# A change to a kernel

A Trainium2 kernel in Tile. Each change is traced through the code before it is run; then its result is given, and at the end why.

## The inputs

From the reference program:

~~~python
kernel_name = 'mk_conv_preact_d2_conv_nhwc768_6fa7ff'
def setup_inputs(seed: int = 0):
    np.random.seed(seed)
    _w = jnp.asarray
    def _rec_inputs():
        import jax
        import jax.numpy as jnp
        _gk = jax.random.key(seed)
        x = -0.0005963 + 1.001 * jax.random.normal(jax.random.fold_in(_gk, 1), (4, 32, 32, 768), jnp.float32)
        return x
    x = _rec_inputs()
    def _L0_conv_setup():
        import jax, jax.numpy as jnp
        import numpy as np
        NUM_HEADS = 12
        def _get_rel_pos(size: int, rel_pos: jnp.ndarray) -> jnp.ndarray:
            coords = jnp.arange(size)[:, None] - jnp.arange(size)[None, :] + (size - 1)
            return rel_pos[coords]
        key = jax.random.key(seed)
        ks = jax.random.split(key, 6)
        C = 768
        hd = C // NUM_HEADS
        H = W = 32
        x = jax.random.normal(ks[0], (4, H, W, C), dtype=jnp.float32)
        Wqkv = jax.random.normal(ks[1], (C, 3 * C), dtype=jnp.float32) * 0.02
        Wproj = jax.random.normal(ks[2], (C, C), dtype=jnp.float32) * 0.02
        bproj = jax.random.normal(ks[3], (C,), dtype=jnp.float32) * 0.02
        rel_pos_h = jax.random.normal(ks[4], (2 * H - 1, hd), dtype=jnp.float32) * 0.02
        rel_pos_w = jax.random.normal(ks[5], (2 * W - 1, hd), dtype=jnp.float32) * 0.02
        return {'x': x, 'Wqkv': Wqkv, 'Wproj': Wproj, 'bproj': bproj, 'rel_pos_h': rel_pos_h, 'rel_pos_w': rel_pos_w}
    _L0_conv_all = _L0_conv_setup()
    _L0_conv_in = {k: v for k, v in _L0_conv_all.items() if k in ('Wqkv', 'Wproj', 'bproj', 'rel_pos_h', 'rel_pos_w', )}
    del _L0_conv_all
    def _L1_conv_setup():
        import jax, jax.numpy as jnp
        import numpy as np
        NUM_HEADS = 12
        def _rel_index(size):
            return jnp.arange(size)[:, None] - jnp.arange(size)[None, :] + (size - 1)
        key = jax.random.key(seed)
        ks = jax.random.split(key, 7)
        B, H, W, C = (192, 14, 14, 768)
        d = C // NUM_HEADS
        L = 2 * 14 - 1
        return {'x': jax.random.normal(ks[0], (B, H, W, C), dtype=jnp.float32), 'qkv_w': jax.random.normal(ks[1], (3 * C, C), dtype=jnp.float32) * 0.02, 'qkv_b': jax.random.normal(ks[2], (3 * C,), dtype=jnp.float32) * 0.02, 'proj_w': jax.random.normal(ks[3], (C, C), dtype=jnp.float32) * 0.02, 'proj_b': jax.random.normal(ks[4], (C,), dtype=jnp.float32) * 0.02, 'rel_pos_h': jax.random.normal(ks[5], (L, d), dtype=jnp.float32) * 0.02, 'rel_pos_w': jax.random.normal(ks[6], (L, d), dtype=jnp.float32) * 0.02}
    _L1_conv_all = _L1_conv_setup()
    _L1_conv_in = {k: v for k, v in _L1_conv_all.items() if k in ('qkv_w', 'qkv_b', 'proj_w', 'proj_b', 'rel_pos_h', 'rel_pos_w', )}
    del _L1_conv_all
    return {
        "x": x,
        "L0_conv_Wqkv": _L0_conv_in["Wqkv"],
        "L0_conv_Wproj": _L0_conv_in["Wproj"],
        "L0_conv_bproj": _L0_conv_in["bproj"],
        "L0_conv_rel_pos_h": _L0_conv_in["rel_pos_h"],
        "L0_conv_rel_pos_w": _L0_conv_in["rel_pos_w"],
        "L1_conv_qkv_w": _L1_conv_in["qkv_w"],
        "L1_conv_qkv_b": _L1_conv_in["qkv_b"],
        "L1_conv_proj_w": _L1_conv_in["proj_w"],
        "L1_conv_proj_b": _L1_conv_in["proj_b"],
        "L1_conv_rel_pos_h": _L1_conv_in["rel_pos_h"],
        "L1_conv_rel_pos_w": _L1_conv_in["rel_pos_w"],
    }
~~~

## The kernel

This version passes the check below.

~~~python
from contextlib import ExitStack
import concourse.bass as bass
import concourse.tile as tile
from concourse import mybir
from concourse._compat import with_exitstack
FP = mybir.dt.float32
AF = mybir.ActivationFunctionType
ALU = mybir.AluOpType
ENGINES = {getattr(mybir.EngineType, e) for e in ("PE", "DVE", "Activation", "Pool", "SP")}
P = 128
B, HW, C = 4, 32, 768
S = HW * HW
NH, D = 12, 64
NC = C // P
NT = S // P
NG, GS = 32, C // 32
EPS = 1e-5
SCALE = D ** -0.5
HALF = 512
LAYERS = 2
NP = NH // 2
FULL = 2 * HW - 1
BIG = 3.0e38
NB = NC // 2
WIDE = HW + 4
ROWS = (slice(0, D), slice(D, P))
UNITS = 35
@with_exitstack
def attention_blocks(ctx: ExitStack, tc: tile.TileContext, a: dict, out: bass.AP):
    nc = tc.nc
    PSUM = bass.MemoryType.PSUM
    const = ctx.enter_context(tc.tile_pool(name="const", bufs=1))
    wpool = ctx.enter_context(tc.tile_pool(name="weights", bufs=1))
    wopool = ctx.enter_context(tc.tile_pool(name="wo", bufs=4))
    upool = ctx.enter_context(tc.tile_pool(name="unit", bufs=UNITS))
    qkpool = ctx.enter_context(tc.tile_pool(name="qk", bufs=2))
    vpool = ctx.enter_context(tc.tile_pool(name="v", bufs=3))
    scpool = ctx.enter_context(tc.tile_pool(name="sc", bufs=6))
    tmppool = ctx.enter_context(tc.tile_pool(name="tmp", bufs=1))
    tbpool = ctx.enter_context(tc.tile_pool(name="tb", bufs=2))
    ptpool = ctx.enter_context(tc.tile_pool(name="pt", bufs=2))
    relpool = ctx.enter_context(tc.tile_pool(name="rel", bufs=3))
    spool = ctx.enter_context(tc.tile_pool(name="sums", bufs=NC // 2))
    small = ctx.enter_context(tc.tile_pool(name="small", bufs=4))
    dram = ctx.enter_context(tc.tile_pool(name="scratch", bufs=1, space=bass.MemoryType.DRAM))
    dram4 = ctx.enter_context(tc.tile_pool(name="scratch4", bufs=5, space=bass.MemoryType.DRAM))
    dram2 = ctx.enter_context(tc.tile_pool(name="scratch2", bufs=2, space=bass.MemoryType.DRAM))
    ps_s = ctx.enter_context(tc.tile_pool(name="ps_s", bufs=2, space=PSUM))
    ps_m = ctx.enter_context(tc.tile_pool(name="ps_m", bufs=2, space=PSUM))
    mid = [dram.tile([C, S], FP, tag=f"mid{b}", name=f"mid{b}") for b in range(B)]
    srcs = [[a["x"][b] for b in range(B)], mid]
    dsts = [mid, [out[b] for b in range(B)]]
    images = [(l, b) for l in range(LAYERS) for b in range(B)]
    NI = len(images)
    NPAIR = NI * NP
    def unit(name):
        return upool.tile([P, HALF], FP, tag="u", name=name)
    xn_of = {im: [[None] * NC, [None] * NC] for im in range(NI)}
    w_of, wv_of, wo_of = {}, {}, {}
    def chunk(rows, c):
        return rows.rearrange("(p c) s -> p c s", c=NC)[:, c, :]
    def load_x(im, c, h):
        l, b = images[im]
        xn_of[im][h][c] = unit(f"xn_{im}_{c}_{h}")
        load_half(xn_of[im][h][c], l, b, c, h)
    def load_half(to, l, b, c, h):
        nc.sync.dma_start(out=to, in_=chunk(srcs[l][b], c)[:, h * HALF : (h + 1) * HALF])
    def weights_of(g, name):
        if (g, name) not in w_of:
            n = NC if name in "ac" else NB
            w_of[g, name] = wpool.tile([P, n, P], FP, tag=f"w{name}", name=f"w{name}_{g}")
        return w_of[g, name]
    def load_w(g, name):
        im, pair = divmod(g, NP)
        src = a[f"wqk{images[im][0]}"][pair, "ac".index(name)]
        nc.sync.dma_start(out=weights_of(g, name), in_=src.rearrange("p (c o) -> p c o", c=NC))
    def load_wv(g):
        im, pair = divmod(g, NP)
        w = wpool.tile([P, NC, 2 * P], FP, tag="wv", name=f"wv_{g}")
        wv_of[g] = w, None
        nc.sync.dma_start(
            out=w, in_=a[f"wv{images[im][0]}"][pair // 2].rearrange("p (c o) -> p c o", c=NC)
        )
    def combine(g, stage):
        wa, wc, t1, t2, t4 = (weights_of(g, name) for name in "ac124")
        sub = lambda to, x, y: nc.gpsimd.tensor_tensor(to, x, y, ALU.subtract)
        if stage == 0:
            sub(t1, wc[:, :NB], wa[:, :NB])
            sub(wc[:, :NB], wc[:, NB:], wc[:, :NB])
        else:
            sub(t2, wc[:, NB:], t1)
            sub(t4, wa[:, NB:], t2)
    def combine_values(g, stage):
        w, t2 = wv_of[g]
        sub = lambda to, x, y: nc.gpsimd.tensor_tensor(to, x, y, ALU.subtract)
        w11, w21 = w[:, :NB, :P], w[:, NB:, :P]
        w12, w22 = w[:, :NB, P:], w[:, NB:, P:]
        if stage == 0:
            sub(w11, w12, w11)
            sub(w12, w22, w12)
        else:
            t2 = wpool.tile([P, NB, P], FP, tag="w2", name=f"wv2_{g}")
            wv_of[g] = w, t2
            sub(t2, w22, w11)
            sub(w21, w21, t2)
    same_group = ptpool.tile([P, 2, 4, NT, 2, HW], FP, tag="pt", name="same_group")
    same_group = same_group.rearrange("p n r k h i -> p (n r k h i)")[:, :P]
    nc.gpsimd.memset(same_group, 1.0)
    for sign, base in ((1, 0), (-1, GS // NC - 1)):
        nc.gpsimd.affine_select(
            out=same_group, in_=same_group, pattern=[[-sign * (GS // NC), NG], [0, GS // NC]],
            compare_op=ALU.is_ge, fill=0.0, base=base, channel_multiplier=sign,
        )
    tabs = []
    for l in range(LAYERS):
        tab = const.tile([P, 2, 2 * HW], FP, tag=f"tab{l}", name=f"tab{l}")
        nc.gpsimd.memset(tab, 0.0)
        for i, ax in enumerate("hw"):
            src = a[f"rel{ax}{l}"]
            n = src.shape[1]
            nc.scalar.dma_start(out=tab[:, i, FULL - n : FULL], in_=src)
            if n < FULL:
                nc.scalar.copy(
                    tab[:, i, : FULL - n],
                    tab[:, i, FULL - n : FULL - n + 1].to_broadcast([P, FULL - n]),
                )
        nc.scalar.mul(tab, tab, 1.0 / SCALE)
        tabs.append(tab.rearrange("p a r -> p (a r)"))
    for c in range(NC):
        for h in range(2):
            load_x(0, c, h)
    for name in "ac":
        load_w(0, name)
    load_wv(0)
    bo = []
    for l in range(LAYERS):
        t = const.tile([P, NC], FP, tag=f"bo{l}", name=f"bo{l}")
        nc.sync.dma_start(out=t, in_=a[f"bo{l}"])
        bo.append(t)
    bqkv = const.tile([P, 3, NP], FP, tag="bqkv", name="bqkv")
    nc.sync.dma_start(out=bqkv, in_=a["bqkv1"].rearrange("p (k n) -> p k n", k=3))
    means = const.tile([P, NI, 2], FP, tag="means", name="means")
    half_stats = {}
    def stats(im, c, i, x):
        if im not in half_stats:
            half_stats[im] = small.tile([P, 2 * NC, 6], FP, tag="st", bufs=2, name=f"st_{im}"), set()
        st, done = half_stats[im]
        nc.vector.bn_stats(st[:, 2 * c + i, :], x)
        done.add((c, i))
        if len(done) == 2 * NC:
            nc.vector.bn_aggr(means[:, im, :], st.rearrange("p n s -> p (n s)"))
    def norm_first():
        for c in range(NC):
            for i in range(2):
                stats(0, c, i, xn_of[0][i][c])
        mean, var = means[:, 0, 0:1], means[:, 0, 1:2]
        work = small.tile([P, NC + 2], FP, tag="nrm", bufs=2, name="nrm_0")
        off, part, inv, shift, root, mid = (work[:, k : k + 1] for k in range(6))
        total = ps_m.tile([P, 2, HALF], FP, tag="m", name="groups_0")[:, :, 0]
        spare = ps_m.tile([P, 2, HALF], FP, tag="m", name="spare_0")
        def busy(x):
            nc.tensor.matmul(spare[:, 0, : x.shape[-1]], lhsT=same_group, rhs=x, start=True, stop=True)
        for c in (NB, NB):
            busy(xn_of[0][1][c])
        nc.tensor.matmul(total[:, 0:1], lhsT=same_group, rhs=mean, start=True, stop=True)
        nc.vector.scalar_tensor_tensor(off, total[:, 0:1], -NC / GS, mean, ALU.mult, ALU.add)
        nc.vector.scalar_tensor_tensor(part, off, off, var, ALU.mult, ALU.add)
        for _ in range(2):
            busy(same_group)
        nc.tensor.matmul(total[:, 1:2], lhsT=same_group, rhs=part, start=True, stop=True)
        for _ in range(4):
            busy(same_group)
        nc.vector.tensor_scalar(mid, total[:, 0:1], NC / GS, None, ALU.mult)
        nc.vector.tensor_scalar(inv, total[:, 1:2], NC / GS, EPS, ALU.mult, ALU.add)
        nc.scalar.activation(root, inv, AF.Sqrt)
        nc.vector.reciprocal(inv, root)
        nc.vector.tensor_scalar(shift, mid, inv, -1.0, ALU.mult, ALU.mult)
        def apply(c, h, scalar):
            x = xn_of[0][h][c]
            if scalar:
                nc.scalar.activation(x, x, AF.Identity, bias=shift, scale=inv)
            else:
                nc.vector.tensor_scalar(x, x, inv, shift, ALU.mult, ALU.add)
        def exponential_table():
            nc.scalar.activation(root, shift, AF.Exp, scale=0.0)
        return apply, exponential_table
    turned = [const.tile([P, HW], FP, tag=f"turned{k}", name=f"turned{k}") for k in range(3)]
    for t in turned:
        nc.gpsimd.memset(t, 0.0)
    def norm(im):
        work = small.tile([P, NC + 2], FP, tag="nrm", bufs=2, name=f"nrm_{im}")
        inv, shift, var = (work[:, k : k + 1] for k in range(3))
        w0, w1, w2 = turned
        n = GS // NC
        by_group = lambda x: x.rearrange("p (g k) -> p g k", k=n)
        def spread(to, x):
            total = work[:, : HW // n]
            nc.vector.tensor_reduce(total, by_group(x), mybir.AxisListType.X, ALU.add)
            nc.vector.tensor_scalar(
                by_group(to), total.unsqueeze(2).to_broadcast([P, HW // n, n]), 1.0 / n, None, ALU.mult
            )
        def group_means():
            nc.vector.tensor_copy(w0[:, :2], means[:, im, :])
            nc.vector.transpose(w1, w0)
            spread(w0, w1)
        def squares():
            nc.gpsimd.tensor_tensor(w1, w1, w0, ALU.subtract)
            nc.gpsimd.tensor_tensor(w1, w1, w1, ALU.mult)
        def group_variances():
            spread(w1, w1)
            nc.vector.transpose(w2, w0)
            nc.vector.transpose(w0, w1)
            nc.vector.tensor_scalar(var, w2[:, 1:2], w0[:, 0:1], EPS, ALU.add, ALU.add)
            nc.scalar.activation(inv, var, AF.Sqrt)
        def inverses():
            nc.vector.reciprocal(inv, inv)
            nc.vector.tensor_scalar(shift, w2[:, 0:1], inv, -1.0, ALU.mult, ALU.mult)
        def apply(c, h):
            x = xn_of[im][h][c]
            nc.scalar.activation(x, x, AF.Identity, bias=shift, scale=inv)
        return {6: group_means, 7: group_variances, 0: inverses}, squares, apply
    sum_tiles = {}
    def sums(im, which, c, engine=nc.gpsimd):
        x0, x1 = xn_of[im]
        if which != 1:
            sum_tiles[im, which, c] = spool.tile(
                [P, HALF], FP, tag=f"s{which}", name=f"s{which}_{im}_{c}"
            )
        s = lambda k: sum_tiles[im, k, c]
        to, x, y = {
            1: lambda: (x1[c], x1[c], x1[c + NB]),
            2: lambda: (s(2), x1[c], x0[c]),
            3: lambda: (s(3), x0[c], x1[c]),
            4: lambda: (s(4), x0[c + NB], s(2)),
        }[which]()
        engine.tensor_tensor(to, x, y, ALU.add if which == 1 else ALU.subtract)
    qk_of, v_of, rel_of, t_of = {}, {}, {}, {}
    class Crossed:
        def __init__(self, make):
            self.make, self.parts = make, None
        def part(self):
            self.parts = self.parts or self.make()
            self.last = next(self.parts, None)
        def between(self, scalar=False):
            x = self.last[:, 0:1]
            if scalar:
                nc.scalar.copy(x, x)
                return
            nc.vector.tensor_reduce(x, x, mybir.AxisListType.X, ALU.max)
    def crossed(t, pairs, two, kept=1):
        n = len(pairs)
        for half in range(2):
            for at in range(n):
                at = n - 1 - at if half else at
                for h in range(2):
                    h = h ^ half
                    to, w, x = two(t, pairs[at], h, ROWS[h ^ half])
                    nc.tensor.matmul(
                        to, lhsT=w, rhs=x, start=at == half == 0, stop=at == 0 and half == 1
                    )
            if half == 0:
                yield two(t, pairs[n - 1], 1, slice(0, P))[kept]
    def products(g, kind):
        im, pair = divmod(g, NP)
        wa, wc, t1, t2, t4 = (weights_of(g, name) for name in "ac124")
        x0, x1 = xn_of[im]
        s2, s3, s4 = ([sum_tiles.get((im, k, c)) for c in range(NB)] for k in (2, 3, 4))
        bias = images[im][0] > 0
        if kind == 0:
            for which, tag in enumerate("qk"):
                qk_of[g, which] = qkpool.tile([P, S], FP, tag=tag, name=f"{tag}_{g}")
        q, k = qk_of[g, 0], qk_of[g, 1]
        t = ps_m.tile([P, 2, HALF], FP, tag="m", name=f"pj_{g}_{kind}")
        ops = {
            0: ((wa, x0), (wa[:, NB:], x0[NB:])),
            1: ((t2, s2), (wc, s3)),
            2: ((t1, x1), (t4, x1[NB:])),
            3: ((wc[:, NB:], s4),),
        }[kind]
        if kind == 3:
            w, x = ops[0]
            for c in range(NB):
                for h, rows in enumerate(ROWS):
                    nc.tensor.matmul(
                        t[:, h, :], lhsT=w[rows, c, :], rhs=x[c][rows, :],
                        start=(c == 0), stop=(c == NB - 1),
                    )
        else:
            yield from crossed(t, range(NB), lambda t, c, h, rows: (
                t[:, h, :], ops[h][0][rows, c, :], ops[h][1][c][rows, :]
            ))
        qs = [q[:, :HALF], q[:, HALF:]]
        ks = [k.rearrange("p (a m) -> p a m", a=4)[:, :, i * P : (i + 1) * P] for i in range(2)]
        ts = [t[:, h, :] for h in range(2)]
        turned = lambda x: x.rearrange("p (m a) -> p a m", a=4)
        kept = qs[1].rearrange("p (a m) -> p a m", a=4)
        def add(to, x, y, which=None):
            if which is None or not bias:
                nc.vector.tensor_tensor(to, x, y, ALU.add)
            else:
                nc.vector.scalar_tensor_tensor(
                    to, x, bqkv[:, which, pair : pair + 1], y, ALU.add, ALU.add
                )
        ts = [turned(x) for x in ts]
        if kind == 0:
            nc.scalar.copy(kept, ts[0])
            add(turned(qs[0]), ts[1], kept, 0)
            early_positions.append(lambda: positions(g, 0))
        elif kind == 1:
            add(ks[0], ts[0], kept)
            add(ks[1], ts[1], ks[0])
        elif kind == 2:
            add(turned(qs[1]), ts[1], ks[1], 0)
            add(ks[0], ts[0], ks[0])
            add(ks[1], ts[0], ks[1], 1)
        else:
            add(ks[0], ts[0], ks[0], 1)
            add(ks[0], ts[1], ks[0])
            if g + 1 < NPAIR:
                later.append(lambda: load_w(g + 1, "c"))
    def values(g, kind):
        im = g // NP
        w, w2 = wv_of[g]
        x0, x1 = xn_of[im]
        s2, s3, s4 = ([sum_tiles.get((im, k, c)) for c in range(NB)] for k in (2, 3, 4))
        if kind in (0, 3):
            v_of[g + kind // 3] = vpool.tile([P, NT, P], FP, tag="v", name=f"v_{g + kind // 3}")
        w11, w21 = w[:, :NB, :P], w[:, NB:, :P]
        w12, w22 = w[:, :NB, P:], w[:, NB:, P:]
        blocks = range(4)
        t = ps_m.tile([P, 2, 4, P], FP, tag="m", name=f"pv_{g}_{kind}")
        if kind == 3:
            for b in blocks:
                for c in range(NB):
                    for h, rows in enumerate(ROWS):
                        nc.tensor.matmul(
                            t[:, h, b, :], lhsT=s4[c][rows, b * P : (b + 1) * P], rhs=w22[rows, c, :],
                            start=(b, c) == (0, 0), stop=(b, c) == (3, NB - 1),
                        )
        else:
            ops = {
                0: ((w11, x0), (w21, x0[NB:])),
                1: ((w2, s2), (w12, s3)),
                2: ((w11, x1), (w21, x1[NB:])),
            }[kind]
            yield from crossed(t, [(b, c) for b in blocks for c in range(NB)], lambda t, bc, h, rows: (
                t[:, h, bc[0], :], ops[h][1][bc[1]][rows, bc[0] * P : (bc[0] + 1) * P],
                ops[h][0][rows, bc[1], :],
            ), 2)
        y00, y10 = v_of[g][:, :4], v_of[g][:, 4:]
        if kind:
            y01, y11 = v_of[g + 1][:, :4], v_of[g + 1][:, 4:]
        ts = [t[:, h] for h in range(2)]
        add = lambda to, x, y: nc.vector.tensor_tensor(to, x, y, ALU.add)
        if kind == 0:
            nc.scalar.copy(y10, ts[0])
            add(y00, ts[1], y10)
        elif kind == 3:
            add(y01, ts[0], y10)
            add(y01, ts[1], y01)
        elif kind == 1:
            add(y11, ts[0], y10)
            add(y01, ts[0], y01)
            add(y11, ts[1], y11)
        else:
            add(y10, ts[1], y11)
            add(y01, ts[0], y01)
            add(y11, ts[0], y11)
            if g + 2 < NPAIR:
                later.append(lambda: load_wv(g + 2))
    def positions(g, i):
        l = images[g // NP][0]
        q = qk_of[g, 0]
        if i == 0:
            t_of[g] = dram2.tile([2 * P, HALF], FP, tag="tdr", name=f"tdr_{g}")
        ps = ps_m.tile([P, 2, 4, P], FP, tag="m", name=f"tp_{g}_{i}")
        for j in range(4):
            for h in range(2):
                rows = slice(h * D, (h + 1) * D)
                at = 4 * i + j
                nc.tensor.matmul(
                    ps[:, h, j, :], lhsT=q[rows, at * P : (at + 1) * P], rhs=tabs[l][rows, :],
                    start=True, stop=True,
                )
        t = tmppool.tile([P, 2 * HW, 2, 4], FP, tag="tmp", name=f"t_{g}_{i}")
        nc.scalar.copy(t, ps[:, :, :, 2 * HW :].rearrange("p h j r -> p r h j"))
        raw = tmppool.tile([P, 2, 4, WIDE], FP, tag="raw", name=f"raw_{g}_{i}")
        first = ps[:, :, 0, 2 * HW - WIDE - 4 * 4 * i : 2 * HW - 4 * 4 * i]
        nc.scalar.copy(
            raw, bass.AP(first.tensor, first.offset, [first.ap[0], first.ap[1], [P - 4, 4], [1, WIDE]])
        )
        return lambda: place_positions(g, i, t, raw)
    def place_positions(g, i, t, raw):
        nc.scalar.dma_start(
            out=t_of[g][i * P : (i + 1) * P, :], in_=t.rearrange("p r h j -> p (r h j)")
        )
        both = relpool.tile([P, 2, 2, 4, HW], FP, tag="rel", name=f"rel_{g}_{i}")
        rel, turned = both[:, 0], both[:, 1].rearrange("p h j r -> p (h j r)")
        rel_of[g, i] = rel, turned
        for y in range(4):
            rows = slice(y * HW, (y + 1) * HW)
            nc.scalar.copy(rel[rows], raw[rows, :, :, WIDE - 1 - HW - y : WIDE - 1 - y])
        later.append(lambda: diagonals(g, i))
    def diagonals(g, i):
        td = t_of[g]
        for y in range(4):
            src = bass.AP(
                td.tensor, td.offset + (i * P + HW * y) * HALF + (HW - 1) * 8,
                [[HALF - 8, HW], [1, 8 * HW]],
            )
            (nc.scalar if y % 2 and not g + i else nc.sync).dma_start(
                out=rel_of[g, i][1][y * HW : (y + 1) * HW], in_=src
            )
    sc_of, st_of, tb_of, pt_of, attn_of = {}, {}, {}, {}, {}
    def biases(g, n):
        (rel, turned), m = rel_of[g, n // 4], n % 4
        turned = turned.rearrange("p (l a h j) -> p h j a l", a=4, h=2, j=4)
        for h in range(2):
            sc = scpool.tile([P, HW, HW], FP, tag="sc", name=f"sc_{g}_{n}_{h}")
            sc_of[g, n, h] = sc
            shape = [P, 4, HW, 8]
            nc.gpsimd.tensor_tensor(
                sc.rearrange("p (a k) (u l) -> p a (k u) l", a=4, l=8),
                rel[:, h, m, :].unsqueeze(1).unsqueeze(3).to_broadcast(shape),
                turned[:, h, m].unsqueeze(2).to_broadcast(shape),
                ALU.add,
            )
    def scores(g, n):
        q, k = qk_of[g, 0], qk_of[g, 1]
        ps = [ps_s.tile([P, S], FP, tag="s", name=f"s_{g}_{n}_{h}") for h in range(2)]
        for i in range(2):
            cols = slice(i * HALF, (i + 1) * HALF)
            for h in range(2):
                rows = slice(h * D, (h + 1) * D)
                nc.tensor.matmul(
                    ps[h][:, cols], lhsT=q[rows, n * P : (n + 1) * P], rhs=k[rows, cols],
                    start=True, stop=True,
                )
        return lambda: exponentials(g, n, ps)
    def exponentials(g, n, ps):
        scale = SCALE if g // NP < B else SCALE * SCALE
        st = small.tile([P, 3, 2], FP, tag="sm", name=f"sm_{g}_{n}")
        st_of[g, n] = st
        for h in range(2):
            sc = sc_of[g, n, h].rearrange("p k j -> p (k j)")
            nc.vector.tensor_tensor_reduce(
                out=sc, in0=ps[h], in1=sc, scale=-scale, scalar=BIG, op0=ALU.add, op1=ALU.min,
                accum_out=st[:, 0, h : h + 1],
            )
            nc.scalar.activation(
                sc, sc, AF.Exp, bias=st[:, 0, h : h + 1], scale=-1.0,
                accum_out=st[:, 1, h : h + 1],
            )
    def divide(g, n):
        st = st_of[g, n]
        last = g + 1 == NPAIR
        nc.vector.reciprocal(st[:, 2, :], st[:, 1, :])
        for h in range(2):
            sc = sc_of[g, n, h].rearrange("p k j -> p (k j)")
            if h == 0 and n in (2, 4) and not last:
                nc.gpsimd.tensor_scalar(sc, sc, st[:, 2, h : h + 1], 1.0, ALU.mult, ALU.mult)
            else:
                nc.scalar.mul(sc, sc, st[:, 2, h : h + 1])
    def turn(g, n):
        tb = tbpool.tile([P, HW, 2, HW], FP, tag="tb", name=f"tb_{g}_{n}")
        for h in range(2):
            nc.vector.transpose(tb[:, :, h, :], sc_of[g, n, h])
        td = dram4.tile([P, S * 2], FP, tag="td", name=f"td_{g}_{n}")
        nc.sync.dma_start(out=td, in_=tb.rearrange("p k h i -> p (k h i)"))
        behind[(2, 1, 1, 0)[n % 4]].append(lambda queue=None: read_back(g, n, td, queue))
    def read_back(g, n, td, queue=None):
        quarter, u = divmod(n, 2)
        if u == 0:
            pt_of[g, quarter] = ptpool.tile(
                [P, 2, 4, NT, 2, HW], FP, tag="pt", name=f"pt_{g}_{quarter}"
            )
        (queue or nc.sync).dma_start(
            out=pt_of[g, quarter][:, u].rearrange("p r k h i -> p r (k h i)"),
            in_=td.rearrange("(r j) (a t) -> (j a) r t", r=4, a=4),
        )
    def weigh(g, quarters):
        if quarters[0] % 2 == 0:
            attn_of.setdefault(g, []).append(unit(f"attn_{g}_{quarters[0] // 2}"))
        n = len(quarters)
        av = ps_m.tile([P, S], FP, tag="m", name=f"av_{g}_{quarters[0]}")[:, : n * 2 * P]
        for at, quarter in enumerate(quarters):
            for k in range(NT):
                for h in range(2):
                    rows = slice(h * D, (h + 1) * D)
                    nc.tensor.matmul(
                        av[rows, at * 2 * P : (at + 1) * 2 * P], lhsT=v_of[g][:, k, rows],
                        rhs=pt_of[g, quarter].rearrange("p n r k h i -> p (n r) k h i")[:, :, k, h, :],
                        start=(k == 0), stop=(k == NT - 1),
                    )
        at = quarters[0] % 2 * 2 * P
        to = attn_of[g][quarters[0] // 2][:, at : at + n * 2 * P]
        im, pair = divmod(g, NP)
        if images[im][0] == 0:
            nc.vector.tensor_copy(to, av)
        else:
            nc.vector.tensor_scalar(to, av, bqkv[:, 2, pair : pair + 1], None, ALU.add)
    CUTS = [0, NC // 2, NC - 1, NC]
    LAST = NI - 1
    tables = {}
    def combined(l, o, stage, held={}):
        if stage == 0:
            tables[l, o] = dram.tile([4, P, NB * P], FP, tag=f"tw{l}_{o}", name=f"tw_{l}_{o}")
            held[l, o] = [unit(f"t{k}_{l}_{o}")[:, : NB * P] for k in range(4)]
            for k, t in enumerate(held[l, o]):
                nc.sync.dma_start(
                    out=t, in_=a[f"wo{l}"][o + k % 2 * NB][:, k // 2 * NB * P : (k // 2 + 1) * NB * P]
                )
            return
        b11, b12, b21, b22 = held[l, o]
        sub = lambda to, x, y: nc.gpsimd.tensor_tensor(to, x, y, ALU.subtract)
        if stage == 1:
            sub(b11, b12, b11)
            sub(b12, b22, b12)
        elif stage == 2:
            sub(b22, b22, b11)
            sub(b21, b21, b22)
        else:
            for k, t in enumerate((b11, b22, b12, b21)):
                nc.sync.dma_start(out=tables[l, o][k], in_=t)
    order = [
        (im, kind, o) for im in range(LAST)
        for kind, o in ("a0", "a1", "a2", "b0", "b1", "b2", "c0", "c1", "d0", "c2", "d1", "d2")
    ]
    order = [(im, kind, int(o)) for im, kind, o in order]
    order_of = {group: at for at, group in enumerate(order)}
    out_weights = {}
    def fetch_out(at):
        if at >= len(order):
            if at < len(order) + 2:
                fetch(3 + 4 * (at - len(order)))
            return
        im, kind, o = order[at]
        l = images[im][0]
        raw = lambda k: a[f"wo{l}"][o + k % 2 * NB][:, k // 2 * NB * P : (k // 2 + 1) * NB * P]
        made = lambda k: tables[l, o][k - 1]
        out_weights[im, kind, o] = []
        for k, src in enumerate({
            "a": lambda: (raw(0), made(3)), "b": lambda: (raw(2), made(2)),
            "c": lambda: (made(1), made(4)), "d": lambda: (raw(3),),
        }[kind]()):
            w = wopool.tile([P, NB, P], FP, tag="wo", name=f"wo_{im}_{kind}{o}_{k}")
            nc.sync.dma_start(out=w, in_=src.rearrange("p (c o) -> p c o", o=P))
            out_weights[im, kind, o].append(w)
    s3_of, kept_x, kept_y = {}, {}, {}
    def out_sums(im, which, c):
        part = lambda k, i: attn_of[im * NP + k * NB + c][i]
        if which == 3:
            s3_of[im, c] = unit(f"os3_{im}_{c}")
        to, x, y, op = {
            3: lambda: (s3_of[im, c], part(0, 0), part(0, 1), ALU.subtract),
            1: lambda: (part(0, 1), part(0, 1), part(1, 1), ALU.add),
            2: lambda: (part(0, 0), part(0, 1), part(0, 0), ALU.subtract),
            4: lambda: (part(1, 0), part(1, 0), part(0, 0), ALU.subtract),
        }[which]()
        nc.gpsimd.tensor_tensor(to, x, y, op)
    def out_product(im, kind, o):
        l = images[im][0]
        ws = out_weights[im, kind, o]
        half = lambda p, i: [attn_of[im * NP + p * NB + c][i] for c in range(NB)]
        t = ps_m.tile([P, 2, HALF], FP, tag="m", name=f"o{kind}_{im}_{o}")
        if kind == "d":
            for c in range(NB):
                for h, rows in enumerate(ROWS):
                    nc.tensor.matmul(
                        t[:, h, :], lhsT=ws[0][rows, c, :], rhs=half(1, 0)[c][rows],
                        start=(c == 0), stop=(c == NB - 1),
                    )
        else:
            xs = {
                "a": lambda: (half(0, 0), [s3_of[im, c] for c in range(NB)]),
                "b": lambda: (half(1, 0), half(0, 0)),
                "c": lambda: (half(0, 1), half(1, 1)),
            }[kind]()
            yield from crossed(t, range(NB), lambda t, c, h, rows: (
                t[:, h, :], ws[h][rows, c, :], xs[h][c][rows]
            ))
        t0, t1 = t[:, 0, :], t[:, 1, :]
        add = lambda to, x, y: nc.vector.tensor_tensor(to, x, y, ALU.add)
        def with_bias(to, x, y, o):
            nc.vector.scalar_tensor_tensor(to, x, bo[l][:, o : o + 1], y, ALU.add, ALU.add)
        if kind == "a":
            kept_x[o], kept_y[o] = unit(f"ox_{im}_{o}"), unit(f"oy_{im}_{o}")
            nc.vector.tensor_copy(kept_x[o], t0)
            add(kept_y[o], t1, kept_x[o])
        elif kind == "b":
            x, y, r = kept_x[o], kept_y[o], unit(f"or_{im}_{o}_0")
            with_bias(r, t0, x, o)
            add(x, t1, x)
            add(y, t1, y)
            complete(im, o, 0, r, 4 if o == 2 else 1)
        elif kind == "c":
            x, y, r = kept_x[o], kept_y[o], unit(f"or_{im}_{o}_1")
            add(x, t0, x)
            with_bias(r, t1, y, o)
            with_bias(y, t0, y, o + NB)
            complete(im, o, 1, r, 14 if o == 2 else 1)
            complete(im, o + NB, 1, y, 14 if o == 2 else 2)
        else:
            x = kept_x[o]
            with_bias(x, t0, x, o + NB)
            add(x, t1, x)
            complete(im, o + NB, 0, x, (3, 6, 14)[o])
        at = order_of[im, kind, o]
        ahead_by = {"d0": (2, 3), "c2": (3,), "d1": (), "d2": (2,)}
        for k in ahead_by.get(f"{kind}{o}", (2,)):
            early.append(lambda k=k: fetch_out(at + k))
    def complete(im, o, i, r, delay):
        l, b = images[im]
        if im + 1 == LAST and delay > 4:
            delay = 2
        def load():
            res = unit(f"res_{im}_{o}_{i}")
            load_half(res, l, b, o, i)
            at_sums.setdefault(here[0] + 1, []).append(lambda: add(res))
        def add(res):
            nc.gpsimd.tensor_tensor(res, res, r, ALU.add)
            at_start.setdefault(here[0] + 1, []).append(lambda: store(res))
        def store(res):
            nc.sync.dma_start(out=chunk(dsts[l][b], o)[:, i * HALF : (i + 1) * HALF], in_=res)
            if l + 1 < LAYERS:
                at_stats.setdefault(here[0], []).append(lambda: stats(im + B, o, i, res))
        at_start.setdefault(here[0] + delay, []).append(load)
    at_start, at_sums, at_stats, here = {}, {}, {}, [0]
    parts = [(o, i) for o in range(NC) for i in range(2)]
    res_of, sum_of = {}, {}
    fetched = [0, 0]
    def fetch(upto):
        l, b = images[LAST]
        while fetched[0] <= min(upto, len(parts) - 1):
            o, i = parts[fetched[0]]
            if i == 0:
                w = wopool.tile([P, NB, P], FP, tag="wo", name=f"wo_{LAST}_{o}")
                nc.sync.dma_start(
                    out=w, in_=a[f"wo{l}"][o][:, : NB * P].rearrange("p (c o) -> p c o", o=P)
                )
                for c in range(NB):
                    wo_of[LAST, o, c] = w[:, c, :]
            res_of[o, i] = unit(f"res_{LAST}_{o}_{i}")
            load_half(res_of[o, i], l, b, o, i)
            fetched[0] += 1
    def fetch_last():
        l = images[NI - 1][0]
        src = a[f"wo{l}"].rearrange("o p (c k) -> c p o k", c=NC)
        for c in range(NC // 2, NC):
            if c + 1 < NC:
                w = weights_of(NPAIR, "ac"[c - NC // 2])
            else:
                w = wpool.tile([P, NC, 2 * P], FP, tag="wv", name=f"w_last_{c}")[:, :, :P]
            nc.sync.dma_start(out=w, in_=src[c])
            for o in range(NC):
                wo_of[NI - 1, o, c] = w[:, o, :]
    def project_out_two(o):
        t = ps_m.tile([P, 2, HALF], FP, tag="m", name=f"oo_{o}")
        yield from crossed(t, range(NB), lambda t, c, i, rows: (
            t[:, i, :], wo_of[LAST, o, c][rows], attn_of[LAST * NP + c][i][rows],
        ))
        for i in range(2):
            put_result(0, o, i, t[:, i, :])
    def project_out(p, o, i):
        c0, c1 = CUTS[p : p + 2]
        t = ps_m.tile([P, S], FP, tag="m", name=f"o_{p}_{o}_{i}")[:, :HALF]
        for c in range(c0, c1):
            nc.tensor.matmul(
                t, lhsT=wo_of[LAST, o, c], rhs=attn_of[LAST * NP + c][i],
                start=(c == c0), stop=(c == c1 - 1),
            )
            if c < c1 - 1:
                yield True
        put_result(p, o, i, t)
        yield True
    def put_result(p, o, i, t):
        l, b = images[LAST]
        if p == 0:
            sum_of[o, i] = to = res_of[o, i]
            nc.vector.scalar_tensor_tensor(to, t, bo[l][:, o : o + 1], to, ALU.add, ALU.add)
        else:
            to = sum_of[o, i]
            nc.vector.tensor_tensor(to, t, to, ALU.add)
        if p == 2:
            nc.sync.dma_start(out=chunk(dsts[l][b], o)[:, i * HALF : (i + 1) * HALF], in_=to)
        if p == 0 and i == 1:
            fetch(2 * o + 9)
    early, later, early_positions = [], [], []
    behind = [[], [], [], []]
    def run(todo):
        while todo:
            todo.pop(0)()
    def prepare(g):
        first, kinds = (g - 1, (1, 2)) if g % 2 else (g, (0, 3))
        groups = {f"G{kind}": Crossed(lambda kind=kind: products(g, kind)) for kind in range(4)}
        for k, kind in enumerate(kinds):
            groups[f"V{k}"] = Crossed(lambda kind=kind: values(first, kind))
        return groups
    out_plan = {
        0: ("b0", "b1", None), 1: ("b2", "c0", None), 2: ("c1", "", "d0"), 3: ("c2", "d1", "d2"),
        4: ("a0", "", ""), 5: ("a1", "a2", None),
    }
    def out_groups(g):
        im, pair = divmod(g, NP)
        plan = out_plan[pair]
        if im == LAST and pair >= 4:
            make = [lambda o=o: project_out_two(o) for o in range(2)] if pair == 4 else [None, None]
        else:
            at = im if pair >= 4 else im - 1
            if at < 0:
                return {}
            make = [
                (lambda name=name: out_product(at, name[0], int(name[1]))) if name else None
                for name in plan if name is not None
            ]
        groups = [make_one and Crossed(make_one) for make_one in make]
        if len(groups) == 2:
            groups.append(groups[1])
        return dict(zip(("O0", "O1", "O next"), groups))
    def put_out(p, groups):
        return [(project_out(p, at // 2, at % 2), CUTS[p + 1] - CUTS[p]) for at in groups]
    def take(groups, n):
        while groups and n > 0:
            group, count = groups[0]
            if next(group, None) is None:
                groups.pop(0)
            else:
                groups[0] = (group, count - 1)
                n -= 1
        while groups and groups[0][1] == 0:
            for _ in groups.pop(0)[0]:
                pass
    streams = [(0, n) for n in range(6)] + [(1, 3), (1, 4), (2, 4), (2, 5), (3, 2), (3, 3)]
    loads = {
        (3, 5): ((0, 0),), (3, 6): ((0, 3),), (4, 0): ((0, 1), (0, 4)), (4, 1): ((1, 0), (1, 1), (0, 2)),
        (4, 2): ((1, 3), (1, 4), (0, 5)), (4, 3): ((1, 2), (1, 5)),
    }
    streams = {at: divmod(k, 2) for k, at in enumerate(streams)}
    out_sum_steps = {
        (4, 1): (0, 3, 0), (4, 2): (0, 3, 1), (4, 3): (0, 3, 2), (5, 2): (0, 1, 0), (5, 4): (0, 1, 1),
        (0, 3): (1, 1, 2), (0, 1): (1, 2, 0), (0, 2): (1, 2, 1), (0, 4): (1, 2, 2),
    }
    combining = {}
    for k in range(LAYERS * NB):
        for stage in range(4):
            combining.setdefault(NT + 4 * k + stage + (stage > 0), []).append((k // NB, k % NB, stage))
    applies = {
        1: ((0, 0), (0, 3)), 2: ((0, 1), (0, 4)), 3: ((1, 0), (1, 1), (0, 2)),
        4: ((1, 3), (1, 4), (0, 5)), 5: ((1, 2), (1, 5)),
    }
    sum_steps = {
        (4, 4): ((3, 0), (3, 1)),
        (4, 5): ((1, 0), (2, 0), (4, 0)),
        (4, 6): ((1, 1), (2, 1), (4, 1)),
        (4, 7): ((3, 2), (1, 2)),
        (5, 0): ((2, 2),),
        (5, 1): ((4, 2),),
    }
    with tc.manual_schedule(engines=ENGINES):
        apply, exponential_table = norm_first()
        for stage in range(2):
            combine(0, stage)
        for h in range(2):
            for c in range(NB):
                apply(c, h, False)
                apply(c + NB, h, True)
        exponential_table()
        for c in range(NB):
            sums(0, 3, c, nc.vector)
        for which in (1, 4):
            for c in range(NB):
                if which == 4:
                    sums(0, 2, c, nc.vector)
                sums(0, which, c)
        now = prepare(0)
        def both(*names):
            for name in names:
                now[name].part()
            for name in names:
                now[name].between(scalar="G0" in names)
            for name in names:
                now[name].part()
        both("G0", "V0")
        placing = [early_positions.pop()()]
        run(placing)
        both("G1", "G2")
        later.pop(0)()
        for stage in range(2):
            combine_values(0, stage)
        load_w(1, "a")
        now["G3"].part()
        positions(0, 1)()
        run(later)
        run(later)
        ahead = prepare(1)
        biases(0, 0)
        scores(0, 0)()
        ahead["G0"].part()
        ahead["G0"].between()
        divide(0, 0)
        biases(0, 1)
        held = []
        same = {
            0: ("O1 previous", "G0", "V0"), 4: ("G1", "G3", "G2"), 5: ("G2", "O0"),
            7: ("O0", "O1", "G0 next"),
        }
        plans = {**same, 1: ("V0", "V1"), 3: ("V1", "G1")}, {**same, 1: ("V0",), 3: ("G1", "V1")}
        first_plan = {
            **same, 0: ("G0", "V3"), 1: ("V0",), 2: ("V0", "V1"), 3: ("V1", "G1"),
        }
        before = {"V3": now["V1"]}
        units = [(g, n) for g in range(NPAIR) for n in range(NT)]
        for at, (g, n) in enumerate(units):
            im, pair = divmod(g, NP)
            end = im == LAST
            here[0] = at
            if n == 0:
                now = dict(ahead) if g + 1 < NPAIR else {}
                ahead = prepare(g + 2) if g + 2 < NPAIR else {}
                if g + 1 < NPAIR:
                    now.update(out_groups(g))
                now["O1 previous"], now["V3"] = before.get("O next"), before.get("V3")
                now["G0 next"] = ahead.get("G0")
                before = now
                if pair == 3 and not end:
                    stages, squares, apply = norm(im + 1)
                todo = []
                if g + 1 == NPAIR:
                    fetch_last()
                    todo = put_out(0, range(4, 12)) + put_out(1, range(12))
                    todo += put_out(2, range(0, 12, 2))
            shares = [3, 6, 0, 6, 6, 6, 0, 6]
            if not end:
                for h, c in loads.get((pair, n), ()):
                    load_x(im + 1, c, h)
            if (pair, n) in streams and im + 1 < B:
                c, i = streams[pair, n]
                x = unit(f"stream_{im + 1}_{c}_{i}")
                load_half(x, 0, im + 1, c, i)
                at_stats.setdefault(at + 2, []).append(
                    lambda im=im, c=c, i=i, x=x: stats(im + 1, c, i, x)
                )
            for part in combining.get(at, []):
                if part[2] % 3 == 0:
                    combined(*part)
            if (pair, n) == (4, 0) and im == 0:
                fetch_out(0)
                fetch_out(1)
            if n == 3 and 0 < g + 1 < NPAIR - 1:
                later.append(lambda: load_w(g + 2, "a"))
            if n not in (2, 6) or at == 2:
                for group in held:
                    group.between()
                held = []
            run(at_start.pop(at, []))
            run(early)
            early, later = later, early
            if at + 2 < len(units):
                biases(*units[at + 2])
            if pair == 2 and n < NB and im:
                out_sums(im - 1, 4, n)
            exps = scores(*units[at + 1]) if at + 1 < len(units) else None
            if n == 7:
                placing = []
            if n == 7 and g + 1 < NPAIR:
                placing.append(positions(g + 1, 1))
            if exps:
                exps()
            if n in (2, 7):
                run(placing)
            run(behind[0])
            behind.append(behind.pop(0))
            if (pair, n) in ((3, 7), (4, 0)) and not end:
                stages[n]()
            pieces = [now[name] for name in (plans[pair % 2] if g else first_plan).get(n, ()) if now.get(name)]
            if n == 0 and len(pieces) == 2:
                pieces.insert(0, None)
            def run_part(k):
                if k < len(pieces) and pieces[k]:
                    group = pieces[k]
                    started = group.parts is not None
                    group.part()
                    if not started and group.last is not None:
                        held.append(group)
            run_part(0)
            turn(g, n)
            done = 2 if n == 0 else len(pieces) if n == 1 or (n, pair % 2) == (3, 0) else 1
            for k in range(1, done):
                run_part(k)
            if n == 1:
                placing = [positions_of() for positions_of in early_positions]
                early_positions.clear()
            if (n, pair % 2) == (3, 0):
                for group in held:
                    group.between(scalar=True)
                held = []
            if at + 1 < len(units):
                divide(*units[at + 1])
            if n in (0, 1) and g + 1 < NPAIR:
                combine(g + 1, n)
            if n in (3, 5) and pair % 2 and g + 1 < NPAIR:
                combine_values(g + 1, n // 4)
            if pair == 4 and not end:
                for h, c in applies.get(n, ()):
                    apply(c, h)
            if not end:
                for which, c in sum_steps.get((pair, n), ()):
                    sums(im + 1, which, c)
            if (pair, n) in out_sum_steps:
                back, which, c = out_sum_steps[pair, n]
                if 0 <= im - back < LAST:
                    out_sums(im - back, which, c)
            for part in combining.get(at, []):
                if part[2] % 3:
                    combined(*part)
            run(at_sums.pop(at, []))
            run(at_stats.pop(at, []))
            if (pair, n) == (3, 6) and not end:
                stages[n]()
                squares()
            if (n, pair % 2) == (3, 1):
                for group in held:
                    group.between()
                held = []
            for k in range(done, len(pieces)):
                run_part(k)
            take(todo, shares[n])
            if n == 6:
                weigh(g, (0, 1))
            elif n == 2 and g:
                weigh(g - 1, (2, 3))
        for reads in behind:
            for read in reads:
                read(nc.scalar)
        take(todo, 24)
        for quarter in (2, 3):
            weigh(NPAIR - 1, (quarter,))
        todo = put_out(2, range(1, 12, 2))
        take(todo, len(todo))
def kernel(
    x, L0_conv_Wqkv, L0_conv_Wproj, L0_conv_bproj, L0_conv_rel_pos_h, L0_conv_rel_pos_w,
    L1_conv_qkv_w, L1_conv_qkv_b, L1_conv_proj_w, L1_conv_proj_b, L1_conv_rel_pos_h,
    L1_conv_rel_pos_w,
):
    import concourse.bacc as bacc
    import numpy as np
    from concourse.bass_utils import run_bass_kernel_spmd
    def by_pair(w):
        w = w.reshape(P, NC, 3, NP, P)[:, :, :2]
        return w.transpose(3, 2, 0, 1, 4).reshape(NP, 2, P, NC * P)
    def by_two(w):
        w = w[:, 2 * C :].reshape(P, NC, NP // 2, 2 * P)
        return w.transpose(2, 0, 1, 3).reshape(NP // 2, P, NC * 2 * P)
    def by_output(w):
        return w.reshape(NC, P, P, NC).transpose(3, 1, 0, 2).reshape(NC, P, NC * P)
    def table(r):
        r = np.asarray(r)[::-1].T
        return np.concatenate([r, r], axis=0)
    arrays = {
        "x": np.asarray(x).reshape(B, S, C).transpose(0, 2, 1),
        "wqk0": by_pair(np.asarray(L0_conv_Wqkv)),
        "wqk1": by_pair(np.asarray(L1_conv_qkv_w).T),
        "wv0": by_two(np.asarray(L0_conv_Wqkv)),
        "wv1": by_two(np.asarray(L1_conv_qkv_w).T),
        "wo0": by_output(np.asarray(L0_conv_Wproj)),
        "wo1": by_output(np.asarray(L1_conv_proj_w).T),
        "bqkv1": np.asarray(L1_conv_qkv_b).reshape(3 * NP, P).T,
        "bo0": np.asarray(L0_conv_bproj).reshape(P, NC),
        "bo1": np.asarray(L1_conv_proj_b).reshape(P, NC),
        "relh0": table(L0_conv_rel_pos_h),
        "relw0": table(L0_conv_rel_pos_w),
        "relh1": table(L1_conv_rel_pos_h),
        "relw1": table(L1_conv_rel_pos_w),
    }
    arrays = {n: np.ascontiguousarray(v) for n, v in arrays.items()}
    nc = bacc.Bacc("TRN2", target_bir_lowering=False, num_devices=1, dynamic_dma_scratch_size=1024)
    aps = {n: nc.dram_tensor(f"in_{n}", v.shape, FP, kind="ExternalInput").ap() for n, v in arrays.items()}
    out = nc.dram_tensor("out", (B, C, S), FP, kind="ExternalOutput").ap()
    with tile.TileContext(nc) as tc:
        attention_blocks(tc, aps, out)
    r = run_bass_kernel_spmd(nc, [{f"in_{n}": v for n, v in arrays.items()}], core_ids=[0])
    got = r.results[0]["out"]
    return np.ascontiguousarray(got.transpose(0, 2, 1)).reshape(B, HW, HW, C)
~~~

## The check

Each version is built for the chip and then run in the instruction-level simulator with its race detector on. The run must end, and the outputs must be finite and agree with the reference within bounds. A version can fail by a data race, a semaphore race, a deadlock, NaN or inf, wrong values, a read of memory that it has not written, or a refusal by the build. The simulator fills memory that was never written with NaN and refuses most reads of bytes that still belong to an earlier tile. Tile gives a tile its slot at its first write; tiles of one tag take their slots in the order in which the code first writes them, while other ready work may be reordered; a deadlock over slots is found when the kernel is built.

## Change 1, to the kernel above

~~~diff
--- before.py
+++ after.py
@@ -24,7 +24,7 @@
 NB = NC // 2
 WIDE = HW + 4
 ROWS = (slice(0, D), slice(D, P))
-UNITS = 35
+UNITS = 34
 @with_exitstack
 def attention_blocks(ctx: ExitStack, tc: tile.TileContext, a: dict, out: bass.AP):
     nc = tc.nc
@@ -453,14 +453,10 @@
             )
     def divide(g, n):
         st = st_of[g, n]
-        last = g + 1 == NPAIR
         nc.vector.reciprocal(st[:, 2, :], st[:, 1, :])
         for h in range(2):
             sc = sc_of[g, n, h].rearrange("p k j -> p (k j)")
-            if h == 0 and n in (2, 4) and not last:
-                nc.gpsimd.tensor_scalar(sc, sc, st[:, 2, h : h + 1], 1.0, ALU.mult, ALU.mult)
-            else:
-                nc.scalar.mul(sc, sc, st[:, 2, h : h + 1])
+            nc.scalar.mul(sc, sc, st[:, 2, h : h + 1])
     def turn(g, n):
         tb = tbpool.tile([P, HW, 2, HW], FP, tag="tb", name=f"tb_{g}_{n}")
         for h in range(2):
@@ -522,6 +518,23 @@
         else:
             for k, t in enumerate((b11, b22, b12, b21)):
                 nc.sync.dma_start(out=tables[l, o][k], in_=t)
+    def single(l, o, which):
+        if which == 1:
+            tables[l, o] = dram.tile([4, P, NB * P], FP, tag=f"tw{l}_{o}", name=f"tw_{l}_{o}")
+        raw = lambda k: a[f"wo{l}"][o + k % 2 * NB][:, k // 2 * NB * P : (k // 2 + 1) * NB * P]
+        made = lambda k: tables[l, o][k - 1]
+        x, y = (unit(f"t{k}_{l}_{o}_{which}")[:, : NB * P] for k in range(2))
+        for to, at in zip((x, y), {
+            1: lambda: (raw(1), raw(0)), 2: lambda: (raw(3), made(1)),
+            4: lambda: (raw(2), made(2)), 3: lambda: (raw(3), raw(1)),
+        }[which]()):
+            nc.sync.dma_start(out=to, in_=at)
+        at_sums.setdefault(here[0] + 2, []).append(
+            lambda: nc.gpsimd.tensor_tensor(x, x, y, ALU.subtract)
+        )
+        at_start.setdefault(here[0] + 3, []).append(
+            lambda: nc.sync.dma_start(out=made(which), in_=x)
+        )
     order = [
         (im, kind, o) for im in range(LAST)
         for kind, o in ("a0", "a1", "a2", "b0", "b1", "b2", "c0", "c1", "d0", "c2", "d1", "d2")
@@ -741,9 +754,11 @@
         (0, 3): (1, 1, 2), (0, 1): (1, 2, 0), (0, 2): (1, 2, 1), (0, 4): (1, 2, 2),
     }
     combining = {}
-    for k in range(LAYERS * NB):
-        for stage in range(4):
-            combining.setdefault(NT + 4 * k + stage + (stage > 0), []).append((k // NB, k % NB, stage))
+    for k in range(NB):
+        for stage, after in enumerate((0, 2, 3, 4)):
+            combining.setdefault(NT + 2 + 10 * k + after, []).append((0, k, stage))
+    singles = [(o, which) for o in range(NB) for which in (1, 2, 4, 3)]
+    singles = {3 * NP * NT + 5 * k: single for k, single in enumerate(singles)}
     applies = {
         1: ((0, 0), (0, 3)), 2: ((0, 1), (0, 4)), 3: ((1, 0), (1, 1), (0, 2)),
         4: ((1, 3), (1, 4), (0, 5)), 5: ((1, 2), (1, 5)),
@@ -843,6 +858,8 @@
             for part in combining.get(at, []):
                 if part[2] % 3 == 0:
                     combined(*part)
+            if at in singles:
+                single(LAYERS - 1, *singles[at])
             if (pair, n) == (4, 0) and im == 0:
                 fetch_out(0)
                 fetch_out(1)
~~~

### Trace

1. Hunks in order.
   - `UNITS = 34`: pool `unit`, tag `u`, [P, 512] fp32, loses one slot.
   - `divide`: the Pool `tensor_scalar` for `h == 0`, n 2 and 4 becomes `nc.scalar.mul`, in place on `sc`.
   - `single(l, o, which)`: new. Two units, two sync loads, a Pool subtract two steps later, a sync store three steps later to DRAM `tables[l, o][which-1]`.
   - `combining`: layer 0 only, at 10+10k plus (0, 2, 3, 4).
   - `singles`: twelve entries at 144+5k.
   - The loop calls `single(LAYERS - 1, *singles[at])` ahead of `run(at_start.pop(at, []))`.

2. `divide`. The scale operand `st[:, 2, h:h+1]` is [P,1] fp32 in SBUF, written by the VectorE reciprocal. The Trainium skill (ScalarE) allows per-partition pointer scales. ScalarE also wrote this `sc` in `exponentials`, and Tile supplies the waits. Multiplying by 1.0 was neutral, so the values stay. Closed.

3. Are the table algebra and slots right? `raw(0..3)` are b11, b12, b21, b22. The old code stored (b11', b22', b12', b21') as made 1..4, with b11'=b12-b11, b12'=b22-b12, b22'=b22-b11', b21'=b21-b22'. The new rows are 1: raw1-raw0; 2: raw3-made1; 4: raw2-made2; 3: raw3-raw1. All agree. Views are [P, 384] on both sides. Closed.

4. Is each table written before it is read?
   - For one o, which=1 loads at s, subtracts at s+2 and stores at s+3. which=2 reads made(1) at s+5; which=4 reads made(2) at s+10, after its store at s+8. `tables[l, o]` is created when which=1.
   - The last single is at 199 and stores at 202. The first layer-1 consumer is order 48 (im 4, a0), fetched after c2 of im 3, which ends at step 192+31=223.
   - Layer 0: o=0 is stored at 14, o=1 at 24, o=2 at 34. `fetch_out(0)` and `(1)` run at 32. `fetch_out(2)` follows a0, which completes at 39, so it runs at 40.
   - The lambdas close over locals of each call. Closed.

5. Slots of tag `u`. Does 34 suffice? T is the step within an image of 48. Lifetimes:
   - xn: 12 until T=32. x0 is last read by G0 at (4,0), x1 by G2 at (4,5).
   - Attention halves of the previous image: 11 at T=0, 12 after the weigh at T=2. The first releases are `out_sums(im - 1, 4, n)` at T=16, 17, 18.
   - `kept_x`, `kept_y`: 6 from T=0. b0, b1 and b2 keep both; c and d consume them later.
   - Current image: one attention half at T=6, a second at the end of T=10.
   - b0 ends at T=7 (`O0`): r0. `complete(..., 1)` loads res0 at 8, adds at 9, stores at 10.
   - b1 ends at T=8 (`O1 previous`): r1. It loads res1 at 9, adds at 10, stores at 11.

6. Middle trip, T=9, im at least 1: 12+12+6+1+r0+res0+r1+res1 = 35. The old count of 35 fits exactly; 34 is one short. Is that already a cycle? The load of res1 on sync must wait for a release. r0 is released by `nc.gpsimd.tensor_tensor(res, res, r, ALU.add)` at T=9, whose res0 was loaded at T=8. Pool's earlier work there is `biases` and `combine`, which need nothing issued on sync after res1. The load only stalls. Not a deadlock.

7. Other peaks in im 1 and 2.
   - T=17: 35, relieved by Pool `out_sums`.
   - T=18: 35, likewise.
   - T=19: 35, relieved by the add that frees `kept_y[0]`; its res was loaded at 18.
   - T=27: 33 + stream + res = 35. The stream loaded at T=26 is released by `bn_stats` at T=28. VectorE can reach that, since `tb` of unit 28 needs only the DMA of unit 26.

   All stall, none closes a cycle. In im 0 there is no previous output, so the four `combined` units fit.

8. im=3 has no streams (`im + 1 < B` is false), but it has singles at T=0, 5, 10, ...
   - T=0: 31+2 = 33.
   - T=5: 30+2 = 32.
   - T=7: with an attention half and r0, 34 before y is freed.
   - T=8: the store of the T=5 single precedes the res0 load in the list, giving 34 after r1.
   - T=9: 35, stalling as in step 6. r0 goes, leaving 34.

9. T=10, at=154, `single(1, 0, 4)`. Live at the start: xn 12, previous attention 12, kept 6, current attention 1, res0, r1, res1 = 34. Two loads ask for x and y, making 36.
   - x needs one release. r1 is freed by the Pool add of T=10, whose res1 is loaded. x gets that slot.
   - y needs another. res0 is next, but its last accesses include `store(res)`, `nc.sync.dma_start(... in_=res)`, in `run(at_start.pop(at, []))`. That comes after `single` in the code and on the same sync queue.
   - res1 is stored at T=11, also on sync. x cannot go, because its subtract reads y.
   - The previous image's halves first leave at T=16. Reaching that needs `turn` for units 11 and up. `tbpool` has two buffers, so unit 12 needs the sync DMA of unit 10, issued behind y.
   - `kept` and xn leave later still.

   So y's load waits for a store queued behind it. `tc.manual_schedule(engines=ENGINES)` lists SP, so sync is taken to keep code order. With 35 slots the same point would just fit (36 less r1); with 34 it does not.

10. Could the store of res0 be taken ahead of y's load? Only if the builder reordered SP work despite the manual schedule. The printed lines name SP in the set. This is the one way out.

11. A later place, T=25, im 3: 33 live, plus x, y and the load of res_y = 36. Freeing r_c1 leaves 35. y of the single is freed only at T=27, which Pool might reach by itself. This is weaker than T=10.

12. Weighing. Algebra, table timing, operand legality and ScalarE division hold. The lowered slot count against two extra units at step 154 leaves y's load waiting on a store behind it in one queue. The forecast is a slot deadlock found at build, with the main doubt being whether SP order is strictly code order.

Verdict before the run: it deadlocks (chance of passing: 27 in 100).

### Result

The version deadlocked.

~~~text
DeadlockException: Deadlock detected!
Tile t1_1_0_4_10864 (needed by I-10866, InstDMACopy from kernel.py::531) is waiting for a slot of tag 'u' of pool 'unit' (bufs=34); all of that tag's slots are held by attn_12_0_7297, attn_12_1_7598, attn_13_0_7829, attn_13_1_8151, attn_14_0_8386, attn_14_1_8680, attn_15_0_8925, attn_15_1_9273, attn_16_0_9524, attn_16_1_9803, attn_17_0_10035, attn_17_1_10367, attn_18_0_10594, ox_2_0_9604, ox_2_1_10116, ox_2_2_10186, oy_2_0_9605, oy_2_1_10117, oy_2_2_10187, res_2_0_0_10708, res_2_1_0_10787, t0_1_0_4_10863, xn_3_0_0_8843, xn_3_0_1_9124, xn_3_1_0_9043, xn_3_1_1_9126, xn_3_2_0_9128, xn_3_2_1_9308, [cut]
Tile sc_19_6_0_11007 (needed by I-11008, InstTensorTensor from kernel.py::422) is waiting for a slot of tag 'sc' of pool 'sc' (bufs=6); all of that tag's slots are held by sc_19_3_0_10797, sc_19_3_1_10799, sc_19_4_0_10868, sc_19_4_1_10870, sc_19_5_0_10936, sc_19_5_1_10938.
Tile pv_20_3_10974 (needed by I-10975, InstMatmult from kernel.py::336) is waiting for a slot of tag 'm' of pool 'ps_m' (bufs=2); all of that tag's slots are held by av_18_2_10901, pj_20_1_10954.
If the tiles on a line above must be live at the same time, raise bufs= for their tag or give some of them another tag.
  line 996, in kernel: with tile.TileContext(nc) as tc:
~~~

## Trying a fix

Step 9 found it: at 154 `t0_1_0_4` holds the last of 34 slots and `t1_1_0_4` waits for `res_2_0_0`, whose store is queued behind it. Moving `singles` to T=32, 38, 40, 42 avoids this and the shortage at T=25 (step 11), keeping `UNITS = 34`.

~~~diff
--- before.py
+++ after.py
@@ -758,6 +758,8 @@
         for stage, after in enumerate((0, 2, 3, 4)):
             combining.setdefault(NT + 2 + 10 * k + after, []).append((0, k, stage))
-    singles = [(o, which) for o in range(NB) for which in (1, 2, 4, 3)]
-    singles = {3 * NP * NT + 5 * k: single for k, single in enumerate(singles)}
+    singles = {
+        NP * NT * (o + 1) + n: (o, which)
+        for o in range(NB) for n, which in ((32, 1), (38, 2), (40, 3), (42, 4))
+    }
     applies = {
         1: ((0, 0), (0, 3)), 2: ((0, 1), (0, 4)), 3: ((1, 0), (1, 1), (0, 2)),
~~~

In images 1 to 3 the old halves leave around T=32, and at T=38 about 28 units live; streams end by T=29. With the singles, each load's count stays at or below 34, even where table 3 overlaps 2 and 4. Table 1 is stored at T=35, table 2 at T=41, before their readers; the last store is 189, before 223. Remaining risk: a miscounted lifetime, or a hidden fault in images 4 to 7. Chance of passing: 85 in 100.

The patched version passed the check.

The patched version passed in the check; it was not run on a chip. The patch cures the fault: no single now falls at step 154 or at T=25, and `UNITS = 34` and the ScalarE division stay. It gives up the even spacing of five steps from step 144, with singles now in images 1 to 3 and table 3 overlapping 2 and 4. `single` still precedes `run(at_start.pop(at, []))`, so a single moved to a step with too few free slots and such a store due could bring the fault back.

## Why change 1 failed

A sync load that finds no slot free deadlocks when the store whose completion is the next release stands behind it on its own queue and nothing else can free a slot first. That follows from the in-order SP queue under `tc.manual_schedule` and first-write slot assignment. The earlier kernel was protected by 35 slots and by `combined` running in image 0 alone: its last stage is at step 32, and image 1 begins at step 48.

On a chip. The build stops while the instructions are being ordered, so no program exists and nothing reaches a chip.

The trace in hindsight. The forecast before the first run was right. Step 9 decided it: its count and the store behind y's load agree with the message and with the order of the code. Step 9 went on through `tbpool`; the nearer stall is likely the attention-half write in `weigh`, which step 5 had placed "at the end of T=10". The message settles the doubt in step 10 for this build: the store was not taken earlier. The later place in step 11 was never reached by the failing build, and the patched version has no single there. Step 11 is wrong that Pool might reach T=27 by itself: Pool's `add(res)` of T=26 reads the `res_y` whose load is waiting, and it comes before the subtract of T=27 in the code. The store of the other residual, at T=26, is on sync behind that load, so by the printed order this place would deadlock too. The pass bears out the table algebra of step 3 and the division of step 2; the timing of layer-1 tables in step 4 belongs to the old steps, and the patched version passed with others.

To carry over. When a change lowers a pool's slot count or adds requests under a manual schedule, count live tiles at each request. Where a request must wait, check whether some release can come without it, or whether every release stands later on the same queue or depends on work that does.
